# A change to a kernel

A Trainium2 kernel in raw Bass. Each change is traced through the code before it is run; then its result is given, and at the end why.

## The inputs

From the reference program:

~~~python
kernel_name = 'mk_xattn_ffn_d2_seqx_r8_34f4f8'
~~~

The reference program's inputs, by name, type and shape:

~~~text
x: float32 [64, 64, 256]
ctx_2048: float32 [64, 64, 256]
L0_xattn_w_in: float32 [192, 64]
L0_xattn_b_in: float32 [192]
L0_xattn_w_out: float32 [64, 64]
L0_xattn_b_out: float32 [64]
L0_xattn_w_ct: float32 [64, 64]
L0_xattn_b_ct: float32 [64]
L0_ffn_weight: float32 [256, 256]
L0_ffn_scale: float32 [256]
L1_xattn_Wq: float32 [64, 64]
L1_xattn_bq: float32 [64]
L1_xattn_Wk: float32 [64, 64]
L1_xattn_bk: float32 [64]
L1_xattn_Wv: float32 [64, 64]
L1_xattn_bv: float32 [64]
L1_xattn_Wo: float32 [64, 64]
L1_xattn_bo: float32 [64]
L1_ffn_w_up_q: int32 [1024, 256]
L1_ffn_w_up_scale: float32 [1024, 4]
L1_ffn_b_up: float32 [1024]
L1_ffn_w_up_lora_a: float32 [256, 16]
L1_ffn_w_up_lora_b: float32 [16, 1024]
L1_ffn_w_down_q: int32 [256, 1024]
L1_ffn_w_down_scale: float32 [256, 16]
L1_ffn_b_down: float32 [256]
L1_ffn_w_down_lora_a: float32 [1024, 16]
L1_ffn_w_down_lora_b: float32 [16, 256]
~~~

## The kernel

This version passes the check below. Parts that the changes do not touch are left out, as marked.

~~~python
import concourse.bass as bass
from concourse import mybir
from contextlib import ExitStack
BATCH = 64
CH = 64
T = 256
HEADS = 8
HD = CH // HEADS
BAND = 64
FF = 1024
RANK = 16
QBLOCK = 64
P = 128
PAIRS = BATCH // 2
HPP = 2 * HEADS
PARTS = 3
SPLIT_ROWS = PARTS * PARTS * HD
SHIFT_ROW = 96
LN_EPS = 1e-5
FFN_EPS = 1e-7
MAX_NORM = 0.99
OUTSIDE = -1.0e30
WIN = T // 2 + BAND
# ... lines 24 to 30 stand in the diff
AHEAD = 3
MINUS_ONES = -(1.0 + 383 / 2 ** 16)
COPY_ROW = 72
def at(r, k, ring=RING):
    i, u = r
    t = u + k
    return (i + t // ring, t % ring)
def num(r, ring=RING):
    return r[0] * ring + r[1]
def active(r, ring=RING):
    return not isinstance(r[0], int) or 0 <= num(r, ring) < PAIRS
# ... lines 42 to 55 left out
    before = sum(0 <= q + d < PAIRS for q in range(-AHEAD, FIRST_FULL) for _, d in jobs)
    return num(r) * len(jobs) + (before - FIRST_FULL * len(jobs) + place)
def build(nc, a, out):
# ... lines 59 to 64 left out
    x_dram = a["x"].rearrange("(n b) c t -> (b c) n t", b=2)
# ... lines 66 to 68 left out
    with stack:
        def sb(name, shape, dt=fp32):
            return stack.enter_context(nc.sbuf_tensor(name, shape, dt))
        def sem(name):
            return stack.enter_context(nc.semaphore(name))
        X = sb("X", [P, PAIRS, T])
        ident = sb("ident", [P, P])
# ... lines 76 to 83 stand in the diff
        up_w = sb("up_w", [P, 2, FF])
        down_w = sb("down_w", [P, FF // P, T])
        up_b = sb("up_b", [P, FF // P])
        down_b = sb("down_b", [P, T])
        up_scale = sb("up_scale", [P, FF // P, T // QBLOCK])
        down_scale = sb("down_scale", [P, 2, FF // QBLOCK])
# ... lines 90 to 95 left out
        gain = sb("gain", [P, PAIRS])
        Qs = sb("Qs", [P, RING, HPP, T], bf16)
        Ks = sb("Ks", [P, RING, HPP, T], bf16)
        probs = sb("probs", [P, 8, 2 * T])
        V = sb("V", [P, RING, 2, HPP, 32])
        xn = sb("xn", [P, RING, T])
# ... lines 102 to 106 left out
        rot = sb("rot", [P, 4, T])
# ... lines 108 to 114 left out
        mixed_in = sb("mixed_in", [P, T])
        relu_out = rot[:, 0, :]
        gated = rot[:, 1, :]
        band_raw = rot[:, :, :].rearrange("p a t -> p (a t)")[:, 0:2 * WIN]
        ff = sb("ff", [P, PAIRS, T])
# ... lines 120 to 125 left out
        down_raw = ff[:, FF // P:2 * FF // P, :].rearrange("p (a b) t -> p a (b t)", a=2).bitcast(i32)
        lora = probs[0:RANK, :, :].rearrange("p h t -> p (h t)")
        lora_in = lora[:, 0:T + FF]
        lora_out = lora[:, T + FF:2 * (T + FF)]
        up_f = ff[:, 2 * FF // P:3 * FF // P, :]
        down_f = ff[:, 3 * FF // P:4 * FF // P, :].rearrange("p (a b) t -> p a (b t)", a=2)
        hidden = [probs, Qs[:, 0:2, :, :].rearrange("p a h t -> p (a h t)").bitcast(fp32)
                  .rearrange("p (h t) -> p h t", h=FF // P)]
        bank = [stack.enter_context(nc.psum_tensor(f"bank{n}", [P, 512], fp32)) for n in range(8)]
        exp_bank, pv_bank = bank[2:4], bank[4]
        score_bank = [bank[0], bank[1], bank[5]]
        job_bank = {"A": bank[6], "B": bank[7]}
# ... lines 138 to 142 left out
        x_in = [sem(f"x_in{c}") for c in range(X_CHUNKS)]
        ffn_in = sem("ffn_in")
        stored = sem("stored")
        cleared_q = sem("cleared_q")
        cleared_k = sem("cleared_k")
        x_vec = sem("x_vec")
        prep_ps = sem("prep_ps")
        prep_read = sem("prep_read")
        dequant_up = sem("dequant_up")
        dequant_down = sem("dequant_down")
        ff0_scaled = sem("ff0_scaled")
        ln_vec = sem("ln_vec")
        ln_var = sem("ln_var")
        ln_std = sem("ln_std")
        ln_ready = sem("ln_ready")
        L = []
# ... lines 159 to 165 stand in the diff
        f_xT = sem("f_xT")
        f_xTs = sem("f_xTs")
        f_mm = sem("f_mm")
        f_sq = sem("f_sq")
# ... lines 170 to 174 left out
        f_upd = sem("f_upd")
# ... lines 176 to 188 left out
        PREP_READS = FF // P + 2
        PREP_BANKS = bank[2:5]
        JOBS_B = (len(JOBS["B"]) * PAIRS, (len(JOBS["B"]) - 1) * PAIRS)
        FFN_LOADS = 10
        NORM_STEPS = 6
        CHUNK = 4
        HB = FF // P
# ... lines 196 to 215 left out
        def wait_job(e, s, l, b, name, pair, what):
            n = job_order(l, b, name, pair)
            if n is not None:
                e.wait_ge(s[f"{b}_{what}"], n + 1)
# ... lines 220 to 223 left out
        def wait_some(e, s, value):
            if not (isinstance(value, int) and value <= 0):
                e.wait_ge(s, value)
# ... lines 227 to 236 left out
        def sync_attention(e, l):
# ... lines 238 to 249 left out
            def lay_out(pair):
# ... lines 251 to 255 left out
                for j in range(PARTS):
                    dst = bass.AP(q_stack, first + j * row, [[PARTS * row, HD], [T, HPP], [1, T]])
# ... lines 258 to 290 left out
        def _(e):
# ... lines 292 to 297 left out
            e.dma_start(rope[:, :, :], a["rope"]).then_inc(consts_in, 16)
            e.wait_ge(cleared_q, 3)
            e.wait_ge(cleared_k, 2)
# ... lines 301 to 303 left out
            with e.Fori(0, PAIRS // CHUNK) as c:
                e.wait_ge(g_upd, c * CHUNK + CHUNK)
                e.dma_start(out_dram[:, bass.ds(c * CHUNK, CHUNK), :],
                            X[:, bass.ds(c * CHUNK, CHUNK), :]).then_inc(stored, 16)
            e.wait_ge(stored, PAIRS // CHUNK * 16)
# ... lines 309 to 315 stand in the diff
                    return
                n = num(pair) * HPP + h
                if h == 0:
                    e.wait_ge(s[f"stack_in{pair[1]}"], (pair[0] + 1) * STACK_IN)
                wait_some(e, s["maxed"], n - SCORE_BANKS + 1)
                dst = bank_of(pair, h)
                if l == 0:
                    nc.tensor.matmul(dst[:, 0:2 * win], ident16[:, :], band16[:, :], start=True, stop=False)
                for blk in range(2):
                    last = nc.tensor.matmul(dst[:, blk * win:(blk + 1) * win],
# ... lines 326 to 329 left out
            def shifted_head(pair, h):
# ... lines 331 to 336 left out
                dst = exp_bank[h % 2]
                for blk in range(2):
                    last = nc.tensor.matmul(dst[:, blk * win:(blk + 1) * win],
# ... lines 340 to 343 left out
            def values_group(pair, g):
# ... lines 345 to 350 left out
                if g == 0:
                    wait_job(e, s, l, "A", "v", pair, "read")
                if g % 2 == 0:
                    wait_some(e, s["heads_out"], num(pair) * 2 + g // 2)
                dst = pv_bank
                for blk in range(2):
                    for j in range(4):
                        head = 4 * g + j
                        first = (g % 2) * T + start(blk)
                        last = nc.tensor.matmul(dst[32 * j:32 * j + 32, first:first + win],
                                                V[:, pair[1], blk, head, :],
# ... lines 362 to 376 stand in the diff
                src = side if l else xn
                wait_bank(e, s, l, "A", "v", pair)
                for blk in range(2):
                    last = nc.tensor.matmul(job_bank["A"][:, blk * P:(blk + 1) * P],
                                            src[:, pair[1], blk * P:(blk + 1) * P], w[:, WV, :],
                                            start=True, stop=True)
                last.then_inc(s["A_filled"], 1)
            def turn_max(b, pair, half):
                if not active(pair):
                    return
                wait_apart(e, (s[f"{b}_read"], job_order(l, b, f"max{half}", pair)),
# ... lines 388 to 390 left out
            def turn_heads(pair, half):
# ... lines 392 to 395 left out
                for blk in range(2):
                    for g in range(2):
                        last = nc.tensor.transpose(job_bank["A"][:, (blk * 2 + g) * P:(blk * 2 + g + 1) * P],
# ... lines 399 to 401 left out
            def turn_back(pair):
                if not active(pair):
                    return
                wait_bank(e, s, l, "B", "back", pair)
                wait_job(e, s, l, "A", "heads1", pair, "read")
                for blk in range(2):
                    last = nc.tensor.transpose(job_bank["B"][:, blk * P:(blk + 1) * P],
                                               normed[:, pair[1], blk, :], ident[:, :])
                last.then_inc(s["B_filled"], 1)
            def iteration(r):
                p1, p2, p3, m1 = at(r, 1), at(r, 2), at(r, AHEAD), at(r, -1)
                for h in range(HPP):
# ... lines 414 to 423 stand in the diff
                        turn_heads(m1, 1)
                    if h == 7:
                        turn_back(m1)
# ... lines 427 to 438 stand in the diff
                    score_head(p1, h)
                    shifted_head(r, h)
                    if h % 4 == VALUES_AT[l]:
# ... lines 442 to 481 stand in the diff
            tensor_attention(e, 0, tensor_prepare)
            def ff0(pair):
                n, u = num(pair, FF0_RING), pair[1]
                if active(pair, FF0_RING):
                    e.wait_ge(f_xn, n + 1)
                    wait_some(e, f_xTs, n - FF0_RING + 1)
                    for blk in range(2):
                        last = nc.tensor.transpose(bank[u][:, blk * P:(blk + 1) * P],
                                                   ff0_xn[:, u, blk * P:(blk + 1) * P], ident[:, :])
                    last.then_inc(f_xT, 1)
                late = at(pair, -FF0_LAG[0], FF0_RING)
                n, u = num(late, FF0_RING), late[1]
                if active(late, FF0_RING):
                    e.wait_ge(f_xTs, n + 1)
                    wait_some(e, f_keep, n - FF0_RING + 1)
                    for blk in range(2):
                        last = nc.tensor.matmul(bank[4 + u][:, 0:T], ff0_xT[:, u, blk * P:(blk + 1) * P],
# ... lines 499 to 505 left out
            def turn_chunk(c, cu):
                for j in range(CHUNK):
# ... lines 508 to 510 left out
                    for blk in range(2):
                        last = nc.tensor.transpose(bank[blk][:, j * P:(j + 1) * P],
                                                   xn[:, j % 2, blk * P:(blk + 1) * P], ident[:, :])
                    last.then_inc(g_xT, 1)
            def up_chunk(c, cu):
                e.wait_ge(g_xTs, 2 * c + 2)
                for hb in range(HB):
                    wait_some(e, g_relu, HB * c + hb - 1)
                    for blk in range(2):
                        last = nc.tensor.matmul(bank[2 + hb % 2][:, :], up_w[:, blk, hb * P:(hb + 1) * P],
                                                xT[:, cu, blk, :], start=(blk == 0), stop=(blk == 1))
                    last.then_inc(g_up, 1)
            def down_chunk(c, cu):
                e.wait_ge(g_relu, HB * c + HB)
                for j in range(CHUNK):
                    wait_some(e, g_upd, CHUNK * c + j - 1)
                    for hb in range(HB):
                        last = nc.tensor.matmul(bank[4 + j % 2][:, 0:T],
# ... lines 529 to 545 left out
        def scalar_attention(e, l, extra=None):
# ... lines 547 to 558 left out
            def high_part(bk, name, pair, parts, column):
# ... lines 560 to 562 left out
                wait_some(e, s[f"{name}_in{u}"], pair[0] * PARTS * 16)
                if l == 0:
                    wait_job(e, s, l, bk, name, pair, "filled")
                    nc.scalar.activation(parts[:, u, 0, :], job_bank[bk][:, 0:T], ACT.Identity,
                                         bias=b[:, column:column + 1]).then_inc(s[f"{name}_high"], 1)
                else:
                    e.wait_ge(s["rot_sum"], num(pair) * 2 + (1 if name == "q" else 2))
# ... lines 570 to 575 stand in the diff
                wait_job(e, s, l, "A", "v", pair, "filled")
                wait_some(e, s["pv_done"], (num(pair) - RING + 1) * 4)
                nc.scalar.activation(V[:, pair[1], :, :, 0:HD].rearrange("p b h d -> p (b h) d"),
                                     job_bank["A"][:, 0:2 * P].rearrange("p (n d) -> p n d", d=HD),
                                     ACT.Copy).then_inc(s["A_read"], 1)
            def heads_out(pair, half):
                if not active(pair):
                    return
                e.wait_ge(s["pv_done"], num(pair) * 4 + 2 * half + 2)
                wait_job(e, s, l, "A", f"heads{half}", at(pair, -1), "filled")
# ... lines 586 to 593 left out
            def back_out(pair):
                if not active(pair):
                    return
                wait_job(e, s, l, "B", "back", pair, "filled")
                nc.scalar.activation(mixed_in[:, :], job_bank["B"][:, 0:T], ACT.Copy).then_inc(s["B_read"], 1)
            def relu(pair):
                if not active(pair):
                    return
                wait_job(e, s, l, "B", "out", pair, "filled")
                wait_some(e, s["gated"], num(pair))
                nc.scalar.activation(relu_out, job_bank["B"][:, 0:T], ACT.Relu,
                                     bias=out_bias[:, 0:1]).then_inc(s["B_read"], 1)
            def iteration(r):
                p1, p2, p3, m1 = at(r, 1), at(r, 2), at(r, AHEAD), at(r, -1)
# ... lines 608 to 613 stand in the diff
                        heads_out(m1, 1)
# ... lines 615 to 624 stand in the diff
                    if h == 10 and l == 0:
                        relu(m1)
                    if h == 12:
                        max_out("A", p1, 0)
                    if h == VALUES_AT[l] + 9:
                        heads_out(r, 0)
                    exp_head(r, h)
# ... lines 632 to 637 stand in the diff
            e.dma_start(down_b[:, :], a["down_b"].partition_broadcast(P)).then_inc(ffn_in, 16)
            e.dma_start(up_b[:, :], a["up_b"]).then_inc(ffn_in, 16)
            e.dma_start(up_raw, a["up_q"].rearrange("(b p) n -> p b n", p=P)).then_inc(ffn_in, 16)
            e.dma_start(up_scale[:, :, :], a["up_scale"].rearrange("(b p) n -> p b n", p=P)).then_inc(ffn_in, 16)
            e.dma_start(down_raw, a["down_q"].rearrange("(b p) n -> p b n", p=P)).then_inc(ffn_in, 16)
            e.dma_start(down_scale[:, :, :],
                        a["down_scale"].rearrange("(b p) n -> p b n", p=P)).then_inc(ffn_in, 16)
            e.dma_start(lora_in, a["lora_in"]).then_inc(ffn_in, 16)
            e.dma_start(lora_out, a["lora_out"]).then_inc(ffn_in, 16)
        def scalar_prepare(e, n):
            if n == -AHEAD:
# ... lines 649 to 679 stand in the diff
            e.wait_ge(ln_var, 3)
            scalar_sqrt(0, PAIRS)
            def ff0(pair):
                n, u = num(pair, FF0_RING), pair[1]
                if active(pair, FF0_RING):
                    e.wait_ge(f_xT, n + 1)
                    wait_some(e, f_mm, n - FF0_RING + 1)
                    nc.scalar.activation(ff0_xT[:, u, :], bank[u][:, 0:T], ACT.Copy).then_inc(f_xTs, 1)
                late = at(pair, -FF0_LAG[1], FF0_RING)
                n, u = num(late, FF0_RING), late[1]
                if active(late, FF0_RING):
                    e.wait_ge(f_mm, n + 1)
                    wait_some(e, f_sq, n - 1)
                    nc.scalar.activation(junk[:, u % 2, :], bank[4 + u][:, 0:T], ACT.Square,
                                         accum_out=sumsq[:, bass.ds(n, 1)]).then_inc(f_sq, 1)
            ff0_steps(e, ff0)
            e.wait_ge(f_sq, PAIRS)
            nc.scalar.activation(tmp[:, 0, :], sumsq[:, :], ACT.Sqrt).then_inc(f_root, 1)
# ... lines 698 to 706 stand in the diff
                wait_some(e, g_up, HB * c - HB)
                for blk in range(2):
                    nc.scalar.activation(xT[:, cu, blk, :], bank[blk][:, :], ACT.Copy).then_inc(g_xTs, 1)
            def relu_chunk(c, cu):
                wait_some(e, g_down, CHUNK * c - CHUNK)
                for hb in range(HB):
                    e.wait_ge(g_up, HB * c + hb + 1)
                    nc.scalar.activation(hidden[cu][:, hb, :], bank[2 + hb % 2][:, :], ACT.Relu,
                                         bias=up_b[:, hb:hb + 1]).then_inc(g_relu, 1)
# ... lines 716 to 724 left out
        def dequantise(e, engine, dst, raw, scale, blocks, signal):
            e.wait_ge(ffn_in, FFN_LOADS * 16)
            engine.tensor_scalar(dst, raw, 7.5, None, ALU.subtract).then_inc(signal, 1)
            e.wait_ge(signal, 1)
            flat = dst.rearrange("p a b -> p (a b)").rearrange("p (s q) -> p s q", q=QBLOCK)
            engine.tensor_tensor(flat, flat, scale[:, :, :].rearrange("p a s -> p (a s)").unsqueeze(2)
                                 .broadcast_to([P, blocks, QBLOCK]), ALU.mult).then_inc(signal, 1)
# ... lines 732 to 747 left out
        def vector_stats(e, pair_value, signal=None):
            nc.vector.bn_stats(stats[:, pair_value, :], X[:, pair_value, :]).then_inc(signal or ln_vec, 1)
        def vector_norm(e, round_, first, end, vec, base):
            c = slice(first, end)
            e.wait_ge(vec, base)
            me, mo = stats[:, c, 1], stats[:, c, 4]
            nc.vector.tensor_tensor(tmp[:, 0, c], me, mo, ALU.add).then_inc(vec, 1)
            nc.vector.tensor_tensor(tmp[:, 1, c], me, mo, ALU.subtract).then_inc(vec, 1)
            nc.vector.tensor_tensor(tmp[:, 2, c], stats[:, c, 2], stats[:, c, 5], ALU.add).then_inc(vec, 1)
            e.wait_ge(vec, base + 3)
            nc.vector.tensor_scalar(mean[:, c], tmp[:, 0, c], 0.5, None, ALU.mult).then_inc(vec, 1)
            nc.vector.scalar_tensor_tensor(out=tmp[:, 3, c], in0=tmp[:, 1, c], scalar=0.25, in1=tmp[:, 1, c],
                                           op0=ALU.mult, op1=ALU.mult).then_inc(vec, 1)
            nc.vector.tensor_scalar(tmp[:, 2, c], tmp[:, 2, c], 1.0 / T, LN_EPS, ALU.mult,
                                    ALU.add).then_inc(vec, 1)
            e.wait_ge(vec, base + NORM_STEPS)
            nc.vector.tensor_tensor(var[:, c], tmp[:, 2, c], tmp[:, 3, c], ALU.add).then_inc(ln_var, 1)
            e.wait_ge(ln_std, round_)
# ... lines 766 to 780 stand in the diff
        def vector_attention(e, l, extra=None):
            s = L[l]
            b = att_b[l]
            win = win_of[l]
            def apply(pair):
                if not active(pair):
                    return
                if l == 0:
                    wait_job(e, s, l, "A", "v", at(pair, -RING), "filled")
                else:
                    wait_job(e, s, l, "A", "q", at(pair, -RING), "filled")
                vector_apply(num(pair), xn[:, pair[1], :], s["xn_ready"])
            def maximum(pair, h):
# ... lines 794 to 798 left out
                nc.vector.tensor_reduce(row_max[:, pair[1], h, :],
                                        bank_of(pair, h)[:, 0:2 * win].rearrange("p (b k) -> p b k", b=2),
                                        AX.X, ALU.max).then_inc(s["maxed"], 1)
            def rest_of(bk, name, pair, parts, rest, column):
                if not active(pair):
                    return
                e.wait_ge(s[f"{name}_high"], num(pair) + 1)
                wait_some(e, s[f"{name}_parts"], num(pair) - RING + 1)
                nc.vector.scalar_tensor_tensor(out=rest[:, pair[1], :], in0=job_bank[bk][:, 0:T],
                                               scalar=b[:, column:column + 1], in1=parts[:, pair[1], 0, :],
                                               op0=ALU.add, op1=ALU.subtract).then_inc(s[f"{bk}_read"], 1)
# ... lines 810 to 822 stand in the diff
                    return
                wait_job(e, s, l, "A", f"heads{half}", pair, "filled")
                turned = job_bank["A"][:, :].rearrange("p (n c) -> p n c", c=32)
                nc.vector.reciprocal(rcp[:, half, :], turned[:, :, HD]).then_inc(s["rcp_done"], 1)
                e.wait_ge(s["rcp_done"], num(pair) * 2 + half + 1)
                wait_job(e, s, l, "B", "back", at(pair, -RING), "filled")
                nc.vector.tensor_tensor(
                    normed[:, pair[1], :, half * CH:(half + 1) * CH].rearrange("p b (h d) -> p b h d", d=HD),
# ... lines 831 to 834 left out
            def update(pair):
                if not active(pair):
                    return
                last = "mix" if l == 0 else "out"
                wait_job(e, s, l, "B", last, pair, "filled")
                bias = b[:, 4:5] if l == 0 else out_bias[:, 1:2]
                nc.vector.scalar_tensor_tensor(out=X[:, num(pair), :], in0=job_bank["B"][:, 0:T], scalar=bias,
                                               in1=X[:, num(pair), :], op0=ALU.add,
                                               op1=ALU.add).then_inc(s["B_read"], 1)
                wait_job(e, s, l, "B", last, pair, "read")
                vector_stats(e, num(pair))
# ... lines 846 to 864 stand in the diff
                        rest_of("B", "k", p3, Kp, k_rest, 1)
                    if l == 0 and h in (0, HEADS):
                        split_max(e, nc.vector, s, l, p1 if h else r, 1 - h // HEADS)
            apply((0, 0))
            iterations(e, iteration, extra and (lambda n: extra(e, n)))
# ... lines 870 to 882 stand in the diff
            def ff0(pair):
                n, u = num(pair, FF0_RING), pair[1]
                if active(pair, FF0_RING):
                    wait_some(e, f_xT, n - FF0_RING + 1)
                    vector_apply(n, ff0_xn[:, u, :], f_xn)
                late = at(pair, -FF0_LAG[2], FF0_RING)
                n, u = num(late, FF0_RING), late[1]
                if active(late, FF0_RING):
                    e.wait_ge(f_sq, n + 1)
                    nc.vector.tensor_copy(ff[:, n, :], bank[4 + u][:, 0:T]).then_inc(f_keep, 1)
# ... lines 893 to 901 left out
            nc.vector.tensor_tensor(gain[:, :], tmp[:, 2, :], tmp[:, 3, :], ALU.mult).then_inc(f_step, 1)
            e.wait_ge(f_step, 3)
            nc.vector.tensor_tensor(tmp[:, 1, :], gain[:, :], tmp[:, 0, :], ALU.mult).then_inc(f_step, 1)
# ... lines 905 to 907 left out
            nc.vector.reciprocal(tmp[:, 3, :], tmp[:, 1, :]).then_inc(f_step, 1)
            e.wait_ge(f_step, 6)
            nc.vector.tensor_scalar(tmp[:, 3, :], tmp[:, 3, :], MAX_NORM, 1.0, ALU.mult, ALU.min).then_inc(f_step, 1)
            e.wait_ge(f_step, 7)
# ... lines 912 to 929 stand in the diff
                    vector_apply(c * CHUNK + j, xn[:, j % 2, :], g_xn)
            def update_chunk(c):
                for j in range(CHUNK):
                    e.wait_ge(g_down, c * CHUNK + j + 1)
                    e.wait_ge(g_bias, c * CHUNK + j + 1)
                    nc.vector.tensor_tensor(X[:, c * CHUNK + j, :], bank[4 + j % 2][:, 0:T],
                                            X[:, c * CHUNK + j, :], ALU.add).then_inc(g_upd, 1)
# ... lines 937 to 943 left out
        def pool_attention(e, l, extra=None):
            s = L[l]
            def split(name, pair, parts, rest, mid, done):
# ... lines 947 to 949 left out
                bk = "A" if name == "q" else "B"
# ... lines 951 to 959 left out
                nc.gpsimd.tensor_scalar(parts[:, u, 1, :], rest[:, u, :], 1.0, None,
                                        ALU.mult).then_inc(s[mid], 1)
                e.wait_ge(s[mid], (n + 1) * total)
                nc.gpsimd.tensor_tensor(parts[:, u, 2, :], rest[:, u, :], parts[:, u, 1, :],
                                        ALU.subtract).then_inc(s[done], 1)
# ... lines 965 to 970 stand in the diff
                nc.gpsimd.tensor_tensor(rest[:, pair[1], :], rot[:, 2 * n, :], rot[:, 2 * n + 1, :],
                                        ALU.add).then_inc(s["rot_sum"], 1)
            def mask_group(pair, g):
                if not active(pair):
# ... lines 975 to 977 left out
                half = P // 2
                def keep(blk, lo, width, base, sign):
                    part = probs[:, first:first + 4, blk * WIN + lo:blk * WIN + lo + width]
# ... lines 981 to 995 left out
            def iteration(r):
                p1, p3, m1 = at(r, 1), at(r, AHEAD), at(r, -1)
                if l == 0:
# ... lines 999 to 1003 left out
                    gate(m1)
                    mask_group(r, 2)
                else:
                    rot_sum("A", "q", p3, 0, q_rest)
                    rot_sum("B", "k", p3, 1, k_rest)
                    split("q", p3, Qp, q_rest, "q_mid", "q_parts")
                    split_max(e, nc.gpsimd, s, l, p1, 0)
                    split("k", p3, Kp, k_rest, "k_mid", "k_parts")
# ... lines 1012 to 1018 stand in the diff
                nc.gpsimd.tensor_tensor(ff0_w[:, blk, :], ff0_w[:, blk, :], ff0_scale[:, :],
                                        ALU.mult).then_inc(ff0_scaled, 1)
        @block.gpsimd
        def _(e):
            nc.gpsimd.memset(Qs[:, :, :, :].rearrange("p a h t -> p (a h t)").bitcast(i32), 0).then_inc(cleared_q, 1)
# ... lines 1024 to 1029 stand in the diff
                for j in range(CHUNK):
                    e.wait_ge(g_xn, c * CHUNK + j + 1)
                    nc.gpsimd.tensor_tensor(X[:, c * CHUNK + j, :], X[:, c * CHUNK + j, :], down_b[:, :],
                                            ALU.add).then_inc(g_bias, 1)
            with e.Fori(0, PAIRS // CHUNK) as c:
                add_bias(c)
def _bd(m):
    import numpy as np
    z = np.zeros_like(m)
    return np.block([[m, z], [z, m]])
def _layouts(i):
# ... lines 1041 to 1055 stand in the diff
    cs = np.stack([np.cos(ang), np.sin(ang) * sign], 1).astype(np.float32)
    rope = np.tile(np.repeat(cs, HEADS, axis=0), (2, 1, 1))
    q = np.arange(P)[:, None]
    k = np.arange(WIN)[None, :]
    band = np.concatenate([np.where(abs((q + b * P) - (k + b * BAND)) <= BAND, 0.0, OUTSIDE) for b in range(2)], 1)
    c = np.ascontiguousarray
    def spread(per_sequence):
# ... lines 1063 to 1071 stand in the diff
        "ident": np.eye(P, dtype=np.float32), "band": band.astype(np.float32),
        "rope": rope,
        "att_w0": c(np.stack(w0, 1)), "att_w1": c(np.stack(w1, 1)),
        "att_b0": c(np.stack(b0, 1)), "att_b1": c(np.stack(b1, 1)),
        "ff0_w": f["L0_ffn_weight"], "ff0_scale": f["L0_ffn_scale"],
        "down_b": f["L1_ffn_b_down"], "up_b": c(f["L1_ffn_b_up"].reshape(FF // P, P).T),
        "up_q": f["L1_ffn_w_up_q"], "up_scale": f["L1_ffn_w_up_scale"],
        "down_q": f["L1_ffn_w_down_q"], "down_scale": f["L1_ffn_w_down_scale"],
# ... lines 1080 to 1097 left out
~~~

## The check

Each version is built for the chip and then run in the instruction-level simulator with its race detector on. The run must end, and the outputs must be finite and agree with the reference within bounds. A version can fail by a data race, a semaphore race, a deadlock, NaN or inf, wrong values, a read of memory that it has not written, or a refusal by the build. The simulator fills memory that was never written with NaN and refuses most reads of bytes that still belong to an earlier tile.

## Change 1, to the kernel above

~~~diff
--- before.py
+++ after.py
@@ -24,7 +24,7 @@
 RING = 3
 VALUES_AT = (3, 2)
 X_CHUNKS = 4
-X_PAIRS = PAIRS // X_CHUNKS
+EARLY = PAIRS // X_CHUNKS
 FF0_RING = 4
 FF0_LAG = (2, 2, 4)
 SCORE_BANKS = 3
@@ -76,8 +76,8 @@
         ident16 = sb("ident16", [P, P], bf16)
         band16 = sb("band16", [P, 2 * WIN], bf16)
         rope = sb("rope", [P, 2, T])
-        att_w = [sb("att_w0", [P, 5, P]), sb("att_w1", [P, 6, P])]
-        att_b = [sb("att_b0", [P, 5]), sb("att_b1", [P, 6])]
+        att_w = [sb("att_w0", [P, 5, P]), sb("att_w1", [P, 4, P])]
+        att_b = [sb("att_b0", [P, 5]), sb("att_b1", [P, 4])]
         out_bias = sb("out_bias", [P, 2])
         ff0_w = sb("ff0_w", [P, 2, T])
         ff0_scale = sb("ff0_scale", [P, T])
@@ -159,7 +159,7 @@
         for l in range(2):
             L.append({n: sem(f"L{l}_{n}") for n in (
                 "xn_ready", "side_in0", "side_in1", "side_in2", "A_filled", "A_read", "B_filled", "B_read", "q_high", "k_high",
-                "q_mid", "k_mid", "q_parts", "k_parts", "rot_mul", "rot_sum", "q_in0", "q_in1", "q_in2", "k_in0", "k_in1", "k_in2",
+                "q_mid", "k_mid", "q_parts", "k_parts", "turned", "rot_mul", "rot_sum", "q_in0", "q_in1", "q_in2", "k_in0", "k_in1", "k_in2",
                 "stack_in0", "stack_in1", "stack_in2", "scored", "maxed", "max_step0", "max_step1", "max_parts0", "max_parts1", "max_in0", "max_in1", "shifted", "exped",
                 "masked", "mask_step", "pv_done", "heads_out", "rcp_done", "mixed", "relued", "gated")})
         f_xn = sem("f_xn")
@@ -309,7 +309,7 @@
         def tensor_attention(e, l, extra=None):
             s = L[l]
             w = att_w[l]
-            WQ, WK, WV, WO = (0, 1, 2, 3) if l == 0 else (0, 2, 4, 5)
+            WQ, WK, WV, WO = 0, 1, 2, 3
             win, start = win_of[l], start_of[l]
             def score_head(pair, h):
                 if not active(pair):
@@ -362,15 +362,13 @@
                                                 probs[:, head % 8, blk * win:(blk + 1) * win],
                                                 start=(blk == 0), stop=(blk == 1), skip_group_check=True)
                 last.then_inc(s["pv_done"], 1)
-            def project(b, name, pair, weights, source, wait):
+            def project(b, name, pair, weight, source, wait):
                 if not active(pair):
                     return
                 wait()
                 wait_bank(e, s, l, b, name, pair)
-                for n, k in enumerate(weights):
-                    last = nc.tensor.matmul(job_bank[b][:, n * T:(n + 1) * T], w[:, k, :], source,
-                                            start=True, stop=True)
-                last.then_inc(s[f"{b}_filled"], 1)
+                nc.tensor.matmul(job_bank[b][:, 0:T], w[:, weight, :], source,
+                                 start=True, stop=True).then_inc(s[f"{b}_filled"], 1)
             def project_v(pair):
                 if not active(pair):
                     return
@@ -414,10 +412,10 @@
                     if h == 3:
                         turn_max("B", r, 1)
                     if h == 2:
-                        project("A", "q", p3, [WQ] if l == 0 else [WQ, WQ + 1], xn[:, p3[1], :],
+                        project("A", "q", p3, WQ, xn[:, p3[1], :],
                                 lambda: e.wait_ge(s["xn_ready"], num(p3) + 1))
-                    if h == 4:
-                        project("B", "k", p3, [WK] if l == 0 else [WK, WK + 1],
+                    if h == 4 + l:
+                        project("B", "k", p3, WK,
                                 (side if l else xn)[:, p3[1], :],
                                 lambda: l and e.wait_ge(s[f"side_in{p3[1]}"], (p3[0] + 1) * 16))
                     if h == 5:
@@ -427,12 +425,12 @@
                     if h == 8:
                         project_v(p2)
                     if h == 10:
-                        project("B", "out", m1, [WO], mixed_in[:, :],
+                        project("B", "out", m1, WO, mixed_in[:, :],
                                 lambda: wait_job(e, s, l, "B", "back", m1, "read"))
                     if h == 12:
                         turn_max("A", p1, 0)
-                    if h == 13 and l == 0:
-                        project("B", "mix", m1, [4], gated,
+                    if h == 14 and l == 0:
+                        project("B", "mix", m1, 4, gated,
                                 lambda: e.wait_ge(s["gated"], num(m1) + 1))
                     if h == 14:
                         turn_heads(r, 0)
@@ -442,40 +440,37 @@
                         values_group(m1 if h < 4 else r, (h // 4 - 1) % 4)
             iterations(e, iteration, extra and (lambda n: extra(e, n)))
         def tensor_prepare(e, n):
+            if n not in (-2, -1):
+                return
             if n == -2:
                 e.wait_ge(consts_in, CONSTS * 16)
                 e.wait_ge(rounded, 2)
-            if n != -1:
-                return
-            e.wait_ge(ffn_in, FFN_LOADS * 16)
-            e.wait_ge(dequant_up, 2)
-            e.wait_ge(dequant_down, 2)
-            job = 0
-            for blk in range(2):
-                for hb in range(HB):
-                    if job % 4 == 0:
-                        wait_some(e, prep_read, job // 4 - 2)
-                    dst = PREP_BANKS[job // 4 % 3][:, job % 4 * P:(job % 4 + 1) * P]
-                    nc.tensor.matmul(dst, up_f[:, hb, blk * P:(blk + 1) * P], ident[:, :], start=True, stop=False)
-                    nc.tensor.matmul(dst, lora_in[:, blk * P:(blk + 1) * P], lora_out[:, hb * P:(hb + 1) * P],
-                                     start=False, stop=True).then_inc(prep_ps, 1)
-                    job += 1
-            for hb in range(HB):
-                for blk in range(2):
-                    if job % 4 == 0:
-                        wait_some(e, prep_read, job // 4 - 2)
-                    dst = PREP_BANKS[job // 4 % 3][:, job % 4 * P:(job % 4 + 1) * P]
+                e.wait_ge(ffn_in, FFN_LOADS * 16)
+                e.wait_ge(dequant_down, 2)
+                blocks = [(hb, blk) for hb in range(HB) for blk in range(2)]
+            else:
+                e.wait_ge(dequant_up, 2)
+                blocks = [(hb, blk) for blk in range(2) for hb in range(HB)]
+            for k, (hb, blk) in enumerate(blocks):
+                job = k + (n + 2) * 2 * HB
+                if k % 4 == 0:
+                    wait_some(e, prep_read, job // 4 - 2)
+                dst = PREP_BANKS[job // 4 % 3][:, job % 4 * P:(job % 4 + 1) * P]
+                if n == -2:
                     nc.tensor.matmul(dst, down_f[:, blk, hb * P:(hb + 1) * P], ident[:, :], start=True, stop=False)
                     nc.tensor.matmul(dst, lora_in[:, T + hb * P:T + (hb + 1) * P],
                                      lora_out[:, FF + blk * P:FF + (blk + 1) * P],
                                      start=False, stop=True).then_inc(prep_ps, 1)
-                    job += 1
-            wait_some(e, prep_read, job // 4 - 2)
-            for l in range(2):
-                nc.tensor.matmul(PREP_BANKS[job // 4 % 3][:, l:l + 1], att_w[l][:, 3 if l == 0 else 5, :],
-                                 att_b[l][:, 2 if l == 0 else 4:(2 if l == 0 else 4) + 1],
-                                 start=True, stop=True).then_inc(prep_ps, 1)
-            e.wait_ge(prep_read, PREP_READS)
+                else:
+                    nc.tensor.matmul(dst, up_f[:, hb, blk * P:(blk + 1) * P], ident[:, :], start=True, stop=False)
+                    nc.tensor.matmul(dst, lora_in[:, blk * P:(blk + 1) * P], lora_out[:, hb * P:(hb + 1) * P],
+                                     start=False, stop=True).then_inc(prep_ps, 1)
+            if n == -1:
+                wait_some(e, prep_read, HB - 2)
+                for l in range(2):
+                    nc.tensor.matmul(PREP_BANKS[HB % 3][:, l:l + 1], att_w[l][:, 3, :], att_b[l][:, 2:3],
+                                     start=True, stop=True).then_inc(prep_ps, 1)
+                e.wait_ge(prep_read, PREP_READS)
         @block.tensor
         def _(e):
             e.wait_ge(weights0_in, 2 * 16)
@@ -570,6 +565,15 @@
                     rest = q_rest if name == "q" else k_rest
                     nc.scalar.activation(parts[:, u, 0, :], rest[:, u, :],
                                          ACT.Copy).then_inc(s[f"{name}_high"], 1)
+            def turn_rows(bk, name, pair, n, column):
+                if not active(pair):
+                    return
+                wait_job(e, s, l, bk, name, pair, "filled")
+                wait_some(e, s["rot_sum"], num(pair) * 2 - 1 + n)
+                half = P // 2
+                for here, there in ((slice(0, half), slice(half, P)), (slice(half, P), slice(0, half))):
+                    nc.scalar.activation(rot[here, 2 * n + 1, :], job_bank[bk][there, 0:T], ACT.Identity,
+                                         bias=b[there, column:column + 1]).then_inc(s["turned"], 1)
             def values_out(pair):
                 if not active(pair):
                     return
@@ -608,6 +612,8 @@
                 for h in range(HPP):
                     if h == 2 and l == 0:
                         high_part("A", "q", p3, Qp, 0)
+                    if h == 2 and l == 1:
+                        turn_rows("A", "q", p3, 0, 0)
                     if h == 3:
                         max_out("B", r, 1)
                     if h == VALUES_AT[l] + 1:
@@ -615,10 +621,12 @@
                     if h == 4 and l == 0:
                         high_part("B", "k", p3, Kp, 1)
                     if h == 5 and l == 1:
+                        turn_rows("B", "k", p3, 1, 1)
+                    if h == 6 and l == 1:
                         high_part("A", "q", p3, Qp, 0)
                     if h == 7:
                         back_out(m1)
-                    if h == 7 and l == 1:
+                    if h == 9 and l == 1:
                         high_part("B", "k", p3, Kp, 1)
                     if h == 8:
                         values_out(p2)
@@ -632,6 +640,10 @@
             iterations(e, iteration, extra and (lambda n: extra(e, n)))
         def scalar_sqrt(first, end):
             nc.scalar.activation(rstd[:, first:end], var[:, first:end], ACT.Sqrt).then_inc(ln_std, 1)
+        def scalar_finish_ff0(e, n):
+            if n == 0:
+                e.wait_ge(ln_var, 5)
+                scalar_sqrt(EARLY, PAIRS)
         def scalar_loads(e):
             e.dma_start(ff0_w[:, :, :], a["ff0_w"].rearrange("(b p) n -> p b n", p=P)).then_inc(ffn_in, 16)
             e.dma_start(ff0_scale[:, :], a["ff0_scale"].partition_broadcast(P)).then_inc(ffn_in, 16)
@@ -649,31 +661,31 @@
                 e.wait_ge(consts_in, CONSTS * 16)
                 nc.scalar.activation(ident16[:, :], ident[:, :], ACT.Copy).then_inc(rounded, 1)
                 nc.scalar.activation(band16[:, :], band_raw, ACT.Copy).then_inc(rounded, 1)
+            if n in (-2, -1):
+                for b in range((n + 2) * HB // 2, (n + 3) * HB // 2):
+                    e.wait_ge(prep_ps, 4 * b + 4)
+                    if n == -2:
+                        dst = down_w[:, 2 * b:2 * b + 2, :].rearrange("p h t -> p (h t)")
+                    else:
+                        dst = up_w[:, (b - HB // 2) // 2, b % 2 * 4 * P:(b % 2 + 1) * 4 * P]
+                    nc.scalar.activation(dst, PREP_BANKS[b % 3][:, :], ACT.Copy).then_inc(prep_read, 1)
             if n == -1:
-                for b in range(HB):
-                    e.wait_ge(prep_ps, 4 * b + 4)
-                    if b < HB // 2:
-                        dst = up_w[:, b // 2, b % 2 * 4 * P:(b % 2 + 1) * 4 * P]
-                    else:
-                        dst = down_w[:, 2 * b - HB:2 * b - HB + 2, :].rearrange("p h t -> p (h t)")
-                    nc.scalar.activation(dst, PREP_BANKS[b % 3][:, :], ACT.Copy).then_inc(prep_read, 1)
                 e.wait_ge(prep_ps, 4 * HB + 2)
                 for l in range(2):
-                    col = 3 if l == 0 else 5
                     nc.scalar.activation(out_bias[:, l:l + 1], PREP_BANKS[HB % 3][:, l:l + 1], ACT.Identity,
-                                         bias=att_b[l][:, col:col + 1]).then_inc(prep_read, 1)
+                                         bias=att_b[l][:, 3:4]).then_inc(prep_read, 1)
             if n == 0:
                 e.wait_ge(ln_var, 2)
-                scalar_sqrt(X_PAIRS, PAIRS)
+                scalar_sqrt(EARLY, PAIRS)
         @block.scalar
         def _(e):
             for c in range(X_CHUNKS):
-                e.dma_start(X[:, c * X_PAIRS:(c + 1) * X_PAIRS, :],
-                            x_dram[:, c * X_PAIRS:(c + 1) * X_PAIRS, :]).then_inc(x_in[c], 16)
+                e.dma_start(X[:, c * EARLY:(c + 1) * EARLY, :],
+                            x_dram[:, c * EARLY:(c + 1) * EARLY, :]).then_inc(x_in[c], 16)
                 if c == 0:
                     scalar_loads(e)
             e.wait_ge(ln_var, 1)
-            scalar_sqrt(0, X_PAIRS)
+            scalar_sqrt(0, EARLY)
             e.wait_ge(weights0_in, 2 * 16)
             e.wait_ge(cleared_q, 3)
             scalar_attention(e, 0, scalar_prepare)
@@ -698,9 +710,9 @@
             e.wait_ge(f_norm, 1)
             nc.scalar.activation(tmp[:, 2, :], tmp[:, 1, :], ACT.Tanh).then_inc(f_tanh, 1)
             e.wait_ge(ln_var, 4)
-            scalar_sqrt(0, PAIRS)
-            scalar_attention(e, 1)
-            e.wait_ge(ln_var, 5)
+            scalar_sqrt(0, EARLY)
+            scalar_attention(e, 1, scalar_finish_ff0)
+            e.wait_ge(ln_var, 6)
             scalar_sqrt(0, PAIRS)
             def turn_out(c, cu):
                 e.wait_ge(g_xT, CHUNK * c + CHUNK)
@@ -766,15 +778,29 @@
             nc.vector.reciprocal(rstd[:, c], rstd[:, c]).then_inc(ln_ready, 1)
             e.wait_ge(ln_ready, round_)
         def vector_prepare(e, n):
+            if n == -AHEAD:
+                dequantise(e, nc.vector, down_f, down_raw, down_scale, 2 * FF // QBLOCK, dequant_down)
             c = n + AHEAD + 1
             if c < X_CHUNKS:
                 e.wait_ge(x_in[c], 16)
-                for pair in range(c * X_PAIRS, (c + 1) * X_PAIRS):
+                for pair in range(c * EARLY, (c + 1) * EARLY):
                     vector_stats(e, pair, x_vec)
-            if n == -2:
-                dequantise(e, nc.vector, down_f, down_raw, down_scale, 2 * FF // QBLOCK, dequant_down)
             if n == 0:
-                vector_norm(e, 2, X_PAIRS, PAIRS, x_vec, PAIRS + NORM_STEPS)
+                vector_norm(e, 2, EARLY, PAIRS, x_vec, PAIRS + NORM_STEPS)
+        def ff0_update(e, part):
+            pairs = range(part * EARLY, (part + 1) * EARLY)
+            for n in pairs:
+                nc.vector.scalar_tensor_tensor(out=X[:, n, :], in0=ff[:, n, :], scalar=gain[:, n:n + 1],
+                                               in1=X[:, n, :], op0=ALU.mult, op1=ALU.add).then_inc(f_upd, 1)
+            for n in pairs:
+                e.wait_ge(f_upd, n + 1)
+                vector_stats(e, n)
+        def vector_finish_ff0(e, n):
+            part = n + AHEAD + 1
+            if part < PAIRS // EARLY:
+                ff0_update(e, part)
+            if n == 0:
+                vector_norm(e, 5, EARLY, PAIRS, ln_vec, 2 * PAIRS + 2 * NORM_STEPS)
         def vector_apply(pair_value, dst, signal):
             nc.vector.tensor_scalar(dst, X[:, pair_value, :], mean[:, bass.ds(pair_value, 1)],
                                     rstd[:, bass.ds(pair_value, 1)], ALU.subtract, ALU.mult).then_inc(signal, 1)
@@ -810,13 +836,10 @@
             def rotate(bk, name, pair, n, column):
                 if not active(pair):
                     return
-                wait_job(e, s, l, bk, name, pair, "filled")
+                e.wait_ge(s["turned"], num(pair) * 4 + 2 * n + 2)
                 wait_some(e, s["rot_sum"], num(pair) * 2 - 1 + n)
                 nc.vector.scalar_tensor_tensor(out=rot[:, 2 * n, :], in0=job_bank[bk][:, 0:T],
                                                scalar=b[:, column:column + 1], in1=rope[:, 0, :],
-                                               op0=ALU.add, op1=ALU.mult).then_inc(s["rot_mul"], 1)
-                nc.vector.scalar_tensor_tensor(out=rot[:, 2 * n + 1, :], in0=job_bank[bk][:, T:2 * T],
-                                               scalar=b[:, column + 1:column + 2], in1=rope[:, 1, :],
                                                op0=ALU.add, op1=ALU.mult).then_inc(s[f"{bk}_read"], 1)
             def normalise(pair, half):
                 if not active(pair):
@@ -846,19 +869,19 @@
             def iteration(r):
                 p1, p3, m1 = at(r, 1), at(r, AHEAD), at(r, -1)
                 for h in range(HPP):
-                    if h == 2 and l == 1:
-                        rotate("A", "q", p3, 0, 0)
-                    if h == 4 and l == 1:
-                        rotate("B", "k", p3, 1, 2)
                     if h == 5:
                         normalise(m1, 1)
                     if h == 6:
                         apply(at(r, AHEAD + 1))
-                    if h == (13, 10)[l]:
+                    if h == (14, 10)[l]:
                         update(m1)
                     if h == 14:
                         normalise(r, 0)
                     maximum(p1, h)
+                    if h == 2 and l == 1:
+                        rotate("A", "q", p3, 0, 0)
+                    if h == 5 and l == 1:
+                        rotate("B", "k", p3, 1, 1)
                     if h == 2 and l == 0:
                         rest_of("A", "q", p3, Qp, q_rest, 0)
                     if h == 4 and l == 0:
@@ -870,13 +893,10 @@
         @block.vector
         def _(e):
             nc.vector.memset(Ks[:, :, :, :].rearrange("p a h t -> p (a h t)").bitcast(i32), 0).then_inc(cleared_k, 1)
-            e.wait_ge(cleared_k, 1)
-            nc.vector.memset(Ks[SHIFT_ROW:SHIFT_ROW + PARTS, :, :, :].rearrange("p a h t -> p (a h t)")
-                             .bitcast(fp32), MINUS_ONES).then_inc(cleared_k, 1)
             e.wait_ge(x_in[0], 16)
-            for pair in range(X_PAIRS):
+            for pair in range(EARLY):
                 vector_stats(e, pair, x_vec)
-            vector_norm(e, 1, 0, X_PAIRS, x_vec, X_PAIRS)
+            vector_norm(e, 1, 0, EARLY, x_vec, EARLY)
             e.wait_ge(weights0_in, 2 * 16)
             vector_attention(e, 0, vector_prepare)
             vector_norm(e, 3, 0, PAIRS, ln_vec, PAIRS)
@@ -912,18 +932,10 @@
             nc.vector.tensor_tensor(gain[:, :], gain[:, :], tmp[:, 3, :], ALU.mult).then_inc(f_step, 1)
             e.wait_ge(f_step, 8)
             e.wait_ge(f_keep, PAIRS)
-            with e.Fori(0, PAIRS // FF0_RING) as i:
-                for u in range(FF0_RING):
-                    n = FF0_RING * i + u
-                    nc.vector.scalar_tensor_tensor(out=X[:, n, :], in0=ff[:, n, :], scalar=gain[:, bass.ds(n, 1)],
-                                                   in1=X[:, n, :], op0=ALU.mult, op1=ALU.add).then_inc(f_upd, 1)
-                for u in range(FF0_RING):
-                    n = FF0_RING * i + u
-                    e.wait_ge(f_upd, n + 1)
-                    vector_stats(e, n)
-            vector_norm(e, 4, 0, PAIRS, ln_vec, 2 * PAIRS + NORM_STEPS)
-            vector_attention(e, 1)
-            vector_norm(e, 5, 0, PAIRS, ln_vec, 3 * PAIRS + 2 * NORM_STEPS)
+            ff0_update(e, 0)
+            vector_norm(e, 4, 0, EARLY, ln_vec, PAIRS + NORM_STEPS + EARLY)
+            vector_attention(e, 1, vector_finish_ff0)
+            vector_norm(e, 6, 0, PAIRS, ln_vec, 3 * PAIRS + 3 * NORM_STEPS)
             def norm_chunk(c):
                 for j in range(CHUNK):
                     wait_some(e, g_xT, c * CHUNK + j - 1)
@@ -965,6 +977,9 @@
             def rot_sum(bk, name, pair, n, rest):
                 if not active(pair):
                     return
+                e.wait_ge(s["turned"], num(pair) * 4 + 2 * n + 2)
+                nc.gpsimd.tensor_tensor(rot[:, 2 * n + 1, :], rot[:, 2 * n + 1, :], rope[:, 1, :],
+                                        ALU.mult).then_inc(s["rot_mul"], 1)
                 wait_job(e, s, l, bk, name, pair, "read")
                 e.wait_ge(s["rot_mul"], num(pair) * 2 + n + 1)
                 wait_some(e, s[f"{name}_parts"], num(pair) - RING + 1)
@@ -1012,7 +1027,7 @@
                     split_max(e, nc.gpsimd, s, l, p1, 1)
             iterations(e, iteration, extra and (lambda n: extra(e, n)))
         def pool_prepare(e, n):
-            if n != -2:
+            if n != -AHEAD:
                 return
             dequantise(e, nc.gpsimd, up_f, up_raw, up_scale, HB * T // QBLOCK, dequant_up)
             for blk in range(2):
@@ -1024,6 +1039,11 @@
             nc.gpsimd.memset(V[:, :, :, :, :], 0.0).then_inc(cleared_q, 1)
             e.wait_ge(cleared_q, 2)
             nc.gpsimd.memset(V[:, :, :, :, HD:HD + 1], 1.0).then_inc(cleared_q, 1)
+            e.wait_ge(cleared_q, 3)
+            e.wait_ge(cleared_k, 1)
+            nc.gpsimd.memset(Ks[SHIFT_ROW:SHIFT_ROW + PARTS, :, :, :].rearrange("p a h t -> p (a h t)")
+                             .bitcast(fp32), MINUS_ONES).then_inc(cleared_k, 1)
+            e.wait_ge(cleared_k, 2)
             pool_attention(e, 0, pool_prepare)
             pool_attention(e, 1)
             def add_bias(c):
@@ -1041,15 +1061,14 @@
     import numpy as np
     f = {k: np.asarray(v) for k, v in i.items()}
     dh = np.arange(CH).reshape(HEADS, HD).T.reshape(-1)
-    turned = np.roll(dh.reshape(HD, HEADS), HD // 2, axis=0).reshape(-1)
     w_in, b_in = f["L0_xattn_w_in"], f["L0_xattn_b_in"]
     wq, wk, wv = w_in[0:CH], w_in[CH:2 * CH], w_in[2 * CH:3 * CH]
     bq, bk, bv = b_in[0:CH], b_in[CH:2 * CH], b_in[2 * CH:3 * CH]
     w0 = [wq[dh].T, wk[dh].T, wv.T, f["L0_xattn_w_out"].T, f["L0_xattn_w_ct"]]
     b0 = [bq[dh], bk[dh], bv, f["L0_xattn_b_out"], f["L0_xattn_b_ct"]]
     wq, wk, bq, bk = f["L1_xattn_Wq"], f["L1_xattn_Wk"], f["L1_xattn_bq"], f["L1_xattn_bk"]
-    w1 = [wq[dh].T, wq[turned].T, wk[dh].T, wk[turned].T, f["L1_xattn_Wv"].T, f["L1_xattn_Wo"].T]
-    b1 = [bq[dh], bq[turned], bk[dh], bk[turned], f["L1_xattn_bv"], f["L1_xattn_bo"]]
+    w1 = [wq[dh].T, wk[dh].T, f["L1_xattn_Wv"].T, f["L1_xattn_Wo"].T]
+    b1 = [bq[dh], bk[dh], f["L1_xattn_bv"], f["L1_xattn_bo"]]
     inv = (1.0 / 10000.0 ** (np.arange(0, HD, 2, dtype=np.float32) / HD)).astype(np.float32)
     ang = np.arange(T, dtype=np.float32)[None, :] * np.concatenate([inv, inv])[:, None]
     sign = np.where(np.arange(HD) < HD // 2, -1.0, 1.0)[:, None]
@@ -1063,9 +1082,9 @@
         m = per_sequence.reshape(2, HD, HEADS, *per_sequence.shape[1:])
         return m.swapaxes(0, 1).reshape(P, *per_sequence.shape[1:])
     w0 = [spread(_bd(w).T).T if n < 2 else _bd(w) for n, w in enumerate(w0)]
-    w1 = [spread(_bd(w).T).T if n < 4 else _bd(w) for n, w in enumerate(w1)]
+    w1 = [spread(_bd(w).T).T if n < 2 else _bd(w) for n, w in enumerate(w1)]
     b0 = [spread(np.tile(b, 2)) if n < 2 else np.tile(b, 2) for n, b in enumerate(b0)]
-    b1 = [spread(np.tile(b, 2)) if n < 4 else np.tile(b, 2) for n, b in enumerate(b1)]
+    b1 = [spread(np.tile(b, 2)) if n < 2 else np.tile(b, 2) for n, b in enumerate(b1)]
     rope = spread(rope)
     return {
         "x": f["x"], "ctx": f["ctx_2048"],
~~~

### Trace

1. The hunks in order.
 - `X_PAIRS` becomes `EARLY` (8).
 - `att_w1` and `att_b1` go from 6 to 4 columns.
 - A semaphore `turned` is added per layer.
 - The WQ..WO indices become 0..3 in both layers.
 - `project` does one matmul of T columns. Layer 1 k moves to h=5, mix to h=14.
 - `tensor_prepare` is split over n=-2 (down) and n=-1 (up), on banks 2..4.
 - `turn_rows` is new on Scalar: job bank to rot[1] and rot[3], with halves swapped. The layer 1 `high_part` calls move to h=6 and h=9.
 - `scalar_finish_ff0` is new. `scalar_prepare` evacuates four banks at n=-2 and four at n=-1.
 - Vector: `dequantise` at n=-3; `ff0_update` and `vector_finish_ff0` are new; `rotate` keeps one product; call places move; the `Ks` shift-row memset goes away.
 - The `ln_vec` and `ln_var` rounds are renumbered.
 - Pool: `rot_sum` does the sine product; preparation moves to n=-3; the shift-row memset arrives.
 - Host: the turned weights and biases are dropped.

2. Weight columns. Host `w1 = [wq, wk, Wv, Wo]`, `b1 = [bq, bk, bv, bo]`, `spread` for n<2. The kernel uses 0, 1, 2, 3; bias column 0 for q and 1 for k; preparation uses `att_w[l][:, 3, :]`, `att_b[l][:, 2:3]` and `3:4`. These match. Layer 0 keeps column 4 for mix.

3. Is a half swap of partitions the old `turned` projection? `spread` orders rows as (HD, 2, HEADS), so partition = d*16 + b*8 + head. The old roll by HD/2 = 4 over d moves 4*16 = 64 partitions. `turn_rows` writes rot[0:64] from bank rows 64:128 and the reverse, with bias from `b[there]`. Row d gets the projection of d±4 plus its own bias, then is multiplied by `rope[:, 1, :]`, whose sign is per destination row. Equal to before. Input and bias start at one partition (64 or 0), the output at the other. Both are quadrant starts. Scalar reads PSUM and writes SBUF, which is legal.

4. `turned` counts. Scalar issues q (h=2) then k (h=5): two increments each. Pair 0: q to 2, k to 4. Pair 5: q to 22, k to 24. Pair 31: 126 and 128. Waits are `num*4 + 2n + 2`: 2 and 4, 22 and 24, 126 and 128. One engine increments, in strict FIFO as the Trainium skill's PSUM page says. Exact.

5. Bank collision between Scalar and Vector on job bank A or B? The skill's PSUM page says two engines reading one bank and quadrant together raise an error. `rotate` waits `turned` for both half reads before it reads `job_bank[bk]`, and only it increments `{bk}_read`. Tensor's next job follows that. Closed.

6. rot hazards. `turn_rows` and `rotate` wait `rot_sum >= num*2 - 1 + n`. Pair 5 q: 9, which is pair 4's q sum (2*4+1); pair 5 k: 10, pair 4's k sum. So rot[2n] and rot[2n+1] are free. Pool multiplies rot[2n+1] in place after `turned`, increments `rot_mul` (11 for pair 5 q), waits 11, and waits the job "read" for rot[2n]. RAW on Pool is guarded. `rope` reaches Pool through Scalar, which waited `consts_in` in layer 0 before any layer 1 `turned`. rot[1] as `gated` of layer 0 ended with mix, `update` and `ln_var` 3, long before.

7. Deadlock in layer 1? Vector h=2: `maximum(p1,2)` then rotate q, which needs Scalar h=2, which needs Tensor's project q at h=2 (before score_head 2). Tensor h=5: project k needs max1 read from B (Scalar h=3); then `turn_heads(m1,1)` needs q read from A (Vector h=2). Vector h=5: `normalise(m1,1)` needs that transpose, then maximum 5, then rotate k, which needs Scalar h=5, which needs project k. Tensor h=7 `turn_back` needs rotate k at Vector h=5. No edge points forward.

8. Scalar h=6 waits `rot_sum` for q, from Pool. Pool must have left the previous iteration: its last call `split_max(p1, 1)` concerns the present r and is needed by `max_out("B", r, 1)`, Scalar h=3; its `split("k")` needs the previous h=9. Both are earlier. Scalar h=9 needs the k sum: turned at h=5, rotate at Vector h=5. Closed.

9. Layer 0 mix at h=14. Tensor issues mix ahead of `turn_heads(r,0)` and score_head 14, waiting `gated`. Pool's gate needs `relu(m1)`, Scalar h=10, ahead of exp_head 10. Vector's update at h=14 follows maxima up to 13, and Tensor's scores up to 13 precede mix. Next B job is max1 at h=3. Job order is unchanged.

10. Preparation. n=-2: jobs 0..15, n=-1: jobs 16..31. The wait at job 12 is prep_read 1 (b=0, bank 0); at 16 it is 2 (b=1, bank 1); at 28 it is 5 (b=4, bank 1). The final pair uses bank 8%3=2, last held by b=5, with wait HB-2=6. Scalar reads b=0..3 then 4..7. Down: bank b holds (hb 2b, blk 0,1), (2b+1, blk 0,1), which is `down_w[:, 2b:2b+2, :]`. Up: b=4..7 gives blk (b-4)//2 and hb 4*(b%2).. as k//8 says. Total reads 8+2 = PREP_READS.

11. Are banks 2..4 and `probs` (lora) free? In iterations -3 and -2, p1 is negative; in -1, score_head(0) uses banks 0, 1, 5 only. exp and values need r>=0. Tensor waits `prep_read` 10 at n=-1. `dequant_down` is produced at Vector n=-3 and `dequant_up` at Pool n=-3. Both wait `ffn_in`, ten loads (two ff0, down_b, up_b, two raw, two scales, two lora), issued by Scalar before its iterations. No cycle.

12. `Ks`. Vector clears all (cleared_k 1), Pool waits 1, writes rows 96..98 and makes it 2, waited by Sync before its copies. Increments are ordered. -(1+383/65536) is 0xBF80BF80 in fp32, exact for memset on either engine. Start partition 96 is unchanged. Pool itself waits `cleared_k` 2. No printed reader lacks the wait; the layout copies' full text is left out.

13. `ln_vec`: layer 0 gives 32, round 3 gives 38, `ff0_update(0)` gives 46 = PAIRS+NORM_STEPS+EARLY. Round 4: 52. Parts 1..3 at n=-3..-1: 76 = 2*32+12, the base of round 5 at n=0. Does an update slip in before? `update(m1)` is active only from r=1. Round 5: 82. Layer 1: 114 = 3*32+18, the base of round 6. `ln_var` waits 4, 5, 6 and `ln_std` rounds agree on Scalar.

14. Late use of X, ff, gain. Iteration n applies pair n+4, so n=0 reads pair 4, within the EARLY eight; pair 8 comes at n=4, after round 5. `f_upd` n+1 precedes each `vector_stats(n)`, at 32 in all. `gain` is complete at f_step 8 and has no later printed writer. `ff` must live into layer 1: its printed views are preparation only, `hidden` uses `probs` and `Qs`. Some alias lines are left out. Scalar at n=0 waits ln_var 5 from Vector n=0, whose `ln_vec` base needs the parts up to n=-1 only. Round 5 touches columns 8..31 of mean, var and rstd, while applies in flight read columns below 8.

15. Space shrinks by 2 columns of 512 bytes plus 8 bytes. The `L` list is 44 names per layer, 88 in all, with some tens beside it, under the 256 on the core, of which some are reserved.

16. Weighing. No fault was found. The riskiest new access is Scalar's write of rot[2n+1] and Pool's in-place multiply, closed by the `rot_sum` wait and by `e.wait_ge(s["turned"], num(pair) * 4 + 2 * n + 2)`. What remains is in left-out lines (aliases of `ff`, `iterations`). The forecast is a pass.

Verdict before the run: it passes the check (chance of passing: 84 in 100).

### Result

The version passed the check.

## Why change 1 passed

A near version failed with a data race:

~~~text
RaceCondition: Serialization hazard (Pool instruction with Q7 core 6 writing SBUF partitions 96-111 then Pool instruction with Q7 core 0 writing SBUF partitions 96-111): the earlier instruction is Pool instruction #7 and engine Pool is only synchronized with Pool instructions through #6 when the current instruction issues; two Q7 cores both reading, or both writing, the same 16 SBUF partitions at the same time can corrupt data and hang the Pool engine (seen on trn2 hardware). Make the Pool engine wait for the earlier instruction's completion before it issues the current one.
Earlier instruction:
[cut]
~~~

From that version to this one:

~~~diff
--- before.py
+++ after.py
@@ -1040,7 +1040,9 @@
             e.wait_ge(cleared_q, 2)
             nc.gpsimd.memset(V[:, :, :, :, HD:HD + 1], 1.0).then_inc(cleared_q, 1)
+            e.wait_ge(cleared_q, 3)
             e.wait_ge(cleared_k, 1)
             nc.gpsimd.memset(Ks[SHIFT_ROW:SHIFT_ROW + PARTS, :, :, :].rearrange("p a h t -> p (a h t)")
                              .bitcast(fp32), MINUS_ONES).then_inc(cleared_k, 1)
+            e.wait_ge(cleared_k, 2)
             pool_attention(e, 0, pool_prepare)
             pool_attention(e, 1)
~~~

The move of the `Ks` shift-row memset from Vector to Pool is where the near version broke.

By the settled rule and the message, Q7 cores are counted from the operand's start partition. The `V` memsets start at partition 0, so core 6 writes 96-111. The memset of `Ks[SHIFT_ROW:SHIFT_ROW + PARTS, ...]` starts at 96, so core 0 writes there. The bytes differ, but the 16 partitions are the same. Two cores writing them together is the serialization hazard.

The near version had no wait on the preceding Pool instruction's completion. Its `e.wait_ge(cleared_k, 1)` covers only Vector's memset. The message reports synchronization through #6 while #7 may still run; #7 is likely `nc.gpsimd.memset(V[:, :, :, :, HD:HD + 1], 1.0)`, since the text is cut.

`e.wait_ge(cleared_q, 3)` waits for exactly that memset. `e.wait_ge(cleared_k, 2)` likewise holds back the next Pool instruction after the start-96 memset; no run shows that wait missing alone. The Trainium skill's GPSIMD page agrees that Pool issue order is no barrier between cores. Before the change Vector wrote those rows, so Pool had no start-96 memset.

On a chip. No chip run of this version is shown, and a pass in the simulator leaves that open.

The trace in hindsight. The forecast was right, though no step named the deciding risk. Step 12 came nearest: it checked `cleared_k` 1 and 2 and the start partition of 96, but omitted `cleared_q` 3 and the overlap of two Q7 cores.

Step 5 is false in "only it increments `{bk}_read`": `values_out` also increments `A_read`, and `back_out` and `update` increment `B_read`.

Step 16's "riskiest new access" is the rot write; the near run shows a fault at the shift-row memset instead.

Steps 7 and 9 rest on left-out job tables, step 11 on the left-out `iterations`, and step 14 on left-out aliases of `ff`. The pass settles these for the simulator only. The recounts hold: 46, 76 and 114 for `ln_vec`, 44 names per layer.

To carry over. When a memset starting at a nonzero partition moves onto Pool, map each operand's partitions to Q7 cores from its own start.
